# A change to a kernel

A Trainium2 kernel in raw Bass. Each change is traced through the code before it is run; then its result is given, and at the end why.

## The inputs

From the reference program:

~~~python
kernel_name = 'mk_cond_seq_d1_seqx_r4_7206e9'
~~~

The reference program's inputs, by name, type and shape:

~~~text
x: float32 [16, 256, 256]
cond_1024: float32 [16, 256]
L0_cond_W_ada: float32 [256, 256]
L0_cond_b_ada: float32 [256]
L0_cond_ln1_g: float32 [256]
L0_cond_ln1_b: float32 [256]
L0_cond_Wqkv: float32 [3072, 256]
L0_cond_qn_g: float32 [64]
L0_cond_qn_b: float32 [64]
L0_cond_kn_g: float32 [64]
L0_cond_kn_b: float32 [64]
L0_cond_Wout: float32 [256, 1024]
L0_cond_mlp_g: float32 [256]
L0_cond_mlp_b: float32 [256]
L0_cond_Wgate: float32 [8, 256]
L0_cond_fc1s: float32 [8, 1024, 256]
L0_cond_b1s: float32 [8, 1024]
L0_cond_fc2s: float32 [8, 256, 1024]
L0_cond_b2s: float32 [8, 256]
~~~

## The kernel

This version passes the check below. Parts that the changes do not touch are left out, as marked.

~~~python
import numpy as np
import concourse.bass as bass
from concourse import mybir
from contextlib import ExitStack
F32 = mybir.dt.float32
F32R = mybir.dt.float32r
BF16 = mybir.dt.bfloat16
I32 = mybir.dt.int32
U32 = mybir.dt.uint32
ALU = mybir.AluOpType
ACT = mybir.ActivationFunctionType
AX = mybir.AxisListType
P = 128
B, N, D = 16, 256, 256
H, HD = 16, 64
E, DD = 8, 1024
TOK = B * N
CAP = TOK // E
EPS = 1e-5
TT = N // P
DC = D // P
HC = DD // P
UNITS = H // 2
GU = UNITS // 2
GW = GU * 2 * HD
TILES = TOK // P
KT = CAP // P
ROW = D + E
BIG = 4096.0
BITS = 30
STEPS = BITS // 2
UPPER_STEPS = 7
UNROLLED = 4
NEWTON = 3
FIRST_LOOPED, LAST_LOOPED = 2, B - 2
CHUNKS = {(7, 0): ("q", 0), (7, 1): ("k", 0), (0, 0): ("q", 1), (0, 1): ("k", 1), (1, 0): ("v", 0), (1, 1): ("v", 1),
          (3, 0): ("q", 0), (3, 1): ("k", 0), (4, 0): ("q", 1), (4, 1): ("k", 1), (5, 0): ("v", 0), (5, 1): ("v", 1)}
ODD_STEPS = (0, 1, 7)
def group_of(b, hp):
    return b * 2 + (3 if hp == 7 else 1 if hp in ODD_STEPS else 2)
def batch_slots(b):
    cur, nxt, prv = 0 <= b < B, b + 1 < B, 1 <= b <= B
    out = [(hp, pos, name, "act") for (hp, pos), (name, _) in CHUNKS.items() if (cur if hp < 2 else nxt)]
    if prv:
        out += [(0, 2, "wout", "dve"), (6, 0, "tokT", "act"), (6, 1, "gate", "dve")]
    if nxt:
        out += [(1, 2, "xT", "act")]
    return sorted(out)
def make_counts():
    table, slots = {}, []
    totals = {}
    def hit(kind, b, key):
        totals[kind] = totals.get(kind, 0) + 1
        table[kind, b, key] = totals[kind]
    for b in range(-1, B + 1):
        cur, nxt, prv = 0 <= b < B, b + 1 < B, 1 <= b <= B
        for hp, pos, name, who in batch_slots(b):
            key = (hp, pos)
            hit("slot", b, key)
            hit(who, b, key)
            slots.append((b, key, who))
            if name in ("q", "k"):
                hit("chunk", b, key)
        for hp, live in ((0, cur or nxt), (4, nxt or prv)):
            if live:
                hit("newton", b, hp)
        for kind, live in (("x_loaded", nxt), ("xr_loaded", cur), ("tok_stored", prv)):
            if live:
# ... lines 69 to 76 left out
COUNTS = make_counts()
def through(kind, b, key):
    if isinstance(b, int):
        return COUNTS[kind, b, key]
    first, second = COUNTS[kind, FIRST_LOOPED, key], COUNTS[kind, FIRST_LOOPED + 1, key]
    step = second - first
    assert COUNTS[kind, LAST_LOOPED, key] == first + step * (LAST_LOOPED - FIRST_LOOPED)
    return b * step + (first - step * FIRST_LOOPED)
def bank_free(b, key):
    bi = b if isinstance(b, int) else FIRST_LOOPED + 1
    if ("free", bi, key) not in COUNTS:
        return None
    who, count = COUNTS["free", bi, key]
    if isinstance(b, int):
        return who, count
    who1, c1 = COUNTS["free", bi + 1, key]
    who0, c0 = COUNTS["free", bi - 1, key]
    assert who0 == who1 == who and c1 - count == count - c0
    return who, b * (c1 - count) + (count - (c1 - count) * bi)
def slot_bank(b, key):
    return COUNTS["bank", b if isinstance(b, int) else FIRST_LOOPED, key]
class Need:
    def __init__(self, eng):
        self.eng = eng
    def __call__(self, sem, count):
        if isinstance(count, int) and count <= 0:
            return
        self.eng.wait_ge(sem, count)
def over_batches(eng, batch):
    batch(-1, cur=False, nxt=True, prv=False)
    batch(0, cur=True, nxt=True, prv=False)
    batch(1, cur=True, nxt=True, prv=True)
    with eng.Fori(FIRST_LOOPED, LAST_LOOPED + 1) as b:
        batch(b, cur=True, nxt=True, prv=True)
    batch(B - 1, cur=True, nxt=False, prv=True)
    batch(B, cur=False, nxt=False, prv=True)
def build(nc, x, condT, w_adaT, vecs, w_qkvT, w_outT, w_gateT, experts, b2s, consts, out):
    ctx = ExitStack()
    with ctx:
        place = [ctx]
        def sb(name, shape, dt=F32):
            return place[0].enter_context(nc.sbuf_tensor(name, shape, dt))
        def ps(name, shape):
            return ctx.enter_context(nc.psum_tensor(name, shape, F32))
        def sem(name):
            return ctx.enter_context(nc.semaphore(name))
        rows_dram = nc.dram_tensor("rows_dram", [TOK, ROW], F32, kind="Internal").ap()
        NV = vecs.shape[1]
        NCON = consts.shape[1]
# ... lines 126 to 132 left out
        partno = con[:, 3 * P + 32:3 * P + 33]
        tileno = iota32
        AT = 3 * P + 33
        same_low_a = con[:, AT:AT + 8]
        same_tile = con[:, AT + 8:AT + 8 + 4 * KT]
        neg_ident = sb("neg_ident", [P, P], BF16)
        same_b = sb("same_b", [P, P], BF16)
        logit = sb("logit", [P, TILES, E])
        NH = 4 * GU * 2
        tok = sb("tok", [P, TT, D])
        xh2 = sb("xh2", [P, TT, D])
        var = sb("var", [P, NH + 4])
        var_half = sb("var_half", [P, NH + 4], I32)
        ny = sb("ny", [P, NH + 4])
        na = sb("na", [P, NH + 4])
        rstd = [sb(f"rstd{i}", [P, NH + 4]) for i in range(2)]
        bn = sb("bn", [P, 4, 6])
        held_v = sb("held_v", [P, 1])
        mv = sb("mv", [P, 4, 2])
        scope = ExitStack()
        place[0] = scope
        condT_sb = sb("condT_sb", [P, DC, B])
        sig = sb("sig", [P, DC, B])
        silu = sb("silu", [P, DC, B])
        wada_sb = sb("wada_sb", [P, DC, D])
        bias1 = sb("bias1", [P, DC, B])
        w_hi = sb("w_hi", [P, DC, 3 * H * HD], F32R)
# ... lines 160 to 163 left out
        wg_sb = sb("wg_sb", [P, DC, E])
        x_sb = sb("x_sb", [P, TT, D])
        xr_sb = sb("xr_sb", [P, TT, D])
        xh = sb("xh", [P, TT, D])
        hT = sb("hT", [P, DC, N])
        hT_hi = sb("hT_hi", [P, DC, N], F32R)
# ... lines 170 to 173 left out
        qn = [sb(f"qn{i}", [P, 4, GW]) for i in range(2)]
        ssum = sb("ssum", [P, NH])
        held_p = sb("held_p", [P, 4])
        V = [sb(f"V{i}", [P, TT, GW]) for i in range(2)]
# ... lines 178 to 183 left out
        m = [sb(f"m{i}", [P, 4], BF16) for i in range(2)]
        prob = [sb(f"prob{i}", [P, 2 * TT * N]) for i in range(2)]
        prob_sum = [sb(f"prob_sum{i}", [P, 2, N]) for i in range(2)]
        rec = sb("rec", [P, N])
# ... lines 188 to 193 left out
        NP = 2 * P
# ... lines 195 to 215 left out
        RA, RB = 32, 16
        AK = P // RB
# ... lines 218 to 281 left out
        normed = sem("normed")
        divided = sem("divided")
        qn_pool_ready = sem("qn_pool_ready")
        lo_ready = sem("lo_ready")
        k_split = sem("k_split")
        prob_summed = sem("prob_summed")
        o_split = sem("o_split")
        wo_ready = sem("wo_ready")
        slot_filled = sem("slot_filled")
        act_read = sem("act_read")
        dve_read = sem("dve_read")
        chunk_summed = sem("chunk_summed")
        rstd_ready = sem("rstd_ready")
        hT_split = sem("hT_split")
        qn_ready = sem("qn_ready")
        xh_ready = sem("xh_ready")
        xh2_ready = sem("xh2_ready")
        dve_step = sem("dve_step")
        free_sem = {"act": act_read, "dve": dve_read}
        class Chain:
            def __init__(self, eng, semaphore, base=0):
                self.eng, self.sem, self.base, self.n = eng, semaphore, base, 0
            def count(self):
                return self.base + self.n
            def base_loop(self, base):
                self.kept, self.base = self.base, self.base + base
            def base_end(self, base):
                self.base = self.kept + base
            def __call__(self, ins):
                self.n += 1
                ins.then_inc(self.sem, 1)
                self.eng.wait_ge(self.sem, self.count())
        logits_ready = sem("logits_ready")
        exp_done = sem("exp_done")
# ... lines 316 to 351 left out
        def raw_qk(g, c):
            return (prob[g][:, :] if c == 0 else qn[1][:, 2 * g:2 * g + 2, :].rearrange("p a n -> p (a n)")).rearrange("p (a n) -> p a n", a=2)
        def raw_v(c):
            return V[c][:, :, :].rearrange("p t n -> p (t n)")
        def split_qk(w, g, c):
            return w[:, c, 0:2 * H * HD].rearrange("p (a g n) -> p g a n", a=2, g=2)[:, g, :, :]
        def three_passes(psum, l_hi, l_lo, r_hi, r_lo, first, last):
            nc.tensor.matmul(psum, l_lo, r_hi, start=first, stop=False)
            nc.tensor.matmul(psum, l_hi, r_lo, start=False, stop=False)
            return nc.tensor.matmul(psum, l_hi, r_hi, start=False, stop=last)
        fc2_bank = (sc[:, 0:D], sc[:, 512:512 + D], av[:, 0:D], pq[:, 0:D])
        def over_experts(eng, expert):
            expert(0, 0, 0)
            expert(1, 0, 1)
            with eng.Fori(1, E // 2 - 1) as i:
                expert(i * 2, i, 0)
                expert(i * 2 + 1, i, 1)
            expert(E - 2, E // 2 - 1, 0)
            expert(E - 1, E // 2 - 1, 1)
        def w_lo_wait(eng, layer, e):
            if isinstance(e, int) and e == 0:
                eng.wait_ge((first_w1_lo_ready, first_w2_lo_ready)[layer - 1], 1)
            else:
                eng.wait_ge((w1_lo_ready, w2_lo_ready)[layer - 1], e)
        def is_last(e):
            return isinstance(e, int) and e == E - 1
        def next_pair(pair, par):
            return pair + 1 if par else pair
        def raw_w(par):
            return fcw[par][:, 0:W1], fcw[par][:, W1:W1 + W2]
        def flat(t):
            return t[:, :, :].rearrange("p a n -> p (a n)")
        def store_rows(sp, b):
            Need(sp)(xh2_ready, b)
            r = (rows_dram[bass.ds((b - 1) * N, N)] if not isinstance(b, int)
                 else rows_dram[(b - 1) * N:b * N])
            sp.dma_start(r[:, 0:D].rearrange("(t p) d -> p t d", p=P), xh2[:, :, :]).then_inc(row_out, 16)
        def phase23_sync(sp):
            need = Need(sp)
            sp.wait_ge(logits_ready, 1)
            sp.dma_start(b2_sb[:, :, :].rearrange("p e d -> p (e d)"),
                         b2s.rearrange("(o e) d -> o (e d)", o=1).to_broadcast([P, E * D])).then_inc(b2_in, 16)
            def load(e, par):
                src = experts[e] if isinstance(e, int) else experts[bass.ds(e, 1)].rearrange("o p n -> p (o n)")
                sp.dma_start(fcw[par][:, :], src[:, 0:W1 + W2]).then_inc(fc_in[par], 16)
            load(0, 0)
            load(1, 1)
            sp.dma_start(b1_sb[:, :, :], experts[:, :, W1 + W2:W1 + W2 + HC].rearrange("e p n -> p e n")).then_inc(b1_in, 16)
            sp.wait_ge(gates_ready, 1)
            sp.dma_start(rows_dram[:, D:ROW].rearrange("(t p) e -> p t e", p=P), gates[:, :, :]).then_inc(gates_out, 16)
            store_rows(sp, B)
            def expert(e, par):
                w_lo_wait(sp, 2, e)
                load(e + 2, par)
            expert(0, 0)
            expert(1, 1)
            with sp.Fori(1, E // 2 - 1) as i:
                expert(i * 2, 0)
                expert(i * 2 + 1, 1)
        def phase23_pool(pool):
            w1, w2 = raw_w(0)
            pool.wait_ge(w1_hi_ready, 1)
            nc.gpsimd.tensor_tensor(flat(w1_lo), w1, flat(w1_hi).bitcast(F32), ALU.subtract).then_inc(first_w1_lo_ready, 1)
            pool.wait_ge(w2_hi_ready, 1)
            nc.gpsimd.tensor_tensor(flat(w2_lo[0]), w2, flat(w2_hi[0]).bitcast(F32), ALU.subtract).then_inc(first_w2_lo_ready, 1)
            pool.wait_ge(index_ready, 1)
            pool.wait_ge(gates_out, 16)
            pool.wait_ge(row_out, B * 16)
            pool.wait_ge(tok_out, B * 16)
            def gather(e):
                par = e % 2
                if e >= 2:
                    pool.wait_ge(y_ready, (e - 1) * KT)
                for k in range(KT):
                    nc.gpsimd.indirect_dma_start(
                        out=got[par][:, k, :], out_offset=None, in_=rows_dram,
                        in_offset=bass.IndirectOffsetOnAxis(ap=index[:, e * KT + k:e * KT + k + 1].bitcast(U32), axis=0),
                        compute_op=ALU.bypass).then_inc(gathered[par], 16)
            gather(0)
            gather(1)
            for e in range(E):
                if e >= 1:
                    pool.wait_ge(scattered, 16 * KT * e)
                for k in range(KT):
                    pool.wait_ge(y_ready, e * KT + k + 1)
                    nc.gpsimd.indirect_dma_start(
                        out=out.rearrange("b n d -> (b n) d"),
                        out_offset=bass.IndirectOffsetOnAxis(ap=index[:, e * KT + k:e * KT + k + 1].bitcast(U32), axis=0),
                        in_=yout[e % 2][:, k, :], in_offset=None,
                        compute_op=ALU.add).then_inc(scattered, 16)
                if e + 2 < E:
                    gather(e + 2)
            pool.wait_ge(scattered, 16 * KT * E)
        def phase23_scalar(act):
            act.wait_ge(logits_ready, 1)
            nc.scalar.activation(gates[:, :, :], gates[:, :, :], ACT.Exp).then_inc(exp_done, 1)
            def split_w1(pair, par):
                act.wait_ge(fc_in[par], (pair + 1) * 16)
                nc.scalar.activation(flat(w1_hi), raw_w(par)[0], ACT.Copy).then_inc(w1_hi_ready, 1)
            def split_w2(par):
                nc.scalar.activation(flat(w2_hi[par]), raw_w(par)[1], ACT.Copy).then_inc(w2_hi_ready, 1)
            def tokens(e):
                act.wait_ge(g_transposed, e + 1)
                if not (isinstance(e, int) and e == 0):
                    act.wait_ge(gT_lo_ready, e)
                for dst in (gT_hi, gT):
                    for c in range(DC):
                        ins = nc.scalar.activation(dst[:, c, :], mx[:, c * CAP:(c + 1) * CAP], ACT.Identity,
                                                   bias=vec[:, MLP_B + c:MLP_B + c + 1], scale=vec[:, MLP_G + c:MLP_G + c + 1])
                ins.then_inc(gT_ready, 1)
            split_w1(0, 0)
            split_w2(0)
            tokens(0)
            act.wait_ge(b1_in, 16)
            def expert(e, pair, par):
                for hc in range(HC):
                    act.wait_ge(fc1_done, e * HC + hc + 1)
                    if not (isinstance(e, int) and e == 0 and hc < 2):
                        act.wait_ge(y_split, e * HC + hc - 1)
                    b1 = (b1_sb[:, e, hc:hc + 1] if isinstance(e, int) else flat(b1_sb)[:, bass.ds(e * HC + hc, 1)])
                    nc.scalar.activation(yT[:, hc % 2, :], ch[hc % 2][:, :], ACT.Gelu_apprx_tanh, bias=b1).then_inc(gelu_done, 1)
                if not is_last(e):
                    split_w1(next_pair(pair, par), 1 - par)
                    tokens(e + 1)
                    split_w2(1 - par)
            over_experts(act, expert)
# ... lines 478 to 483 left out
            def totals(step):
                pe.wait_ge(counted_ready, step)
                nc.tensor.matmul(av[:, 0:3], same_b[:, :], cnt[:, :], start=True, stop=True).then_inc(totals_ready, 1)
# ... lines 487 to 548 left out
        def phase23_vector(dve, chain, last_rows):
            V_ = nc.vector
# ... lines 551 to 553 left out
            top3 = top[:, :].rearrange("p (t o) -> p t o", o=1).to_broadcast([P, TILES, E])
            V_.tensor_tensor(gates[:, :, :], logit[:, :, :], top3, ALU.subtract).then_inc(logits_ready, 1)
            dve.wait_ge(exp_done, 1)
            chain(V_.tensor_reduce(top[:, :], gates[:, :, :], AX.X, ALU.add))
            chain(V_.reciprocal(top[:, :], top[:, :]))
            V_.tensor_tensor(gates[:, :, :], gates[:, :, :], top3, ALU.mult).then_inc(gates_ready, 1)
            V_.memset(zeros[:, :], 0.0)
            V_.tensor_copy(tile_b[:, :].rearrange("p (t e) -> p t e", e=E),
# ... lines 562 to 569 left out
            def search_step(of, totals):
                chain(V_.tensor_tensor(trial[:, :], bits[:, :], thr_i.to_broadcast([P, 3]), ALU.bitwise_or))
                for k in range(3):
                    ins = V_.tensor_scalar(hit[:, k, :], of, trial[:, k:k + 1].bitcast(F32), 0.0, ALU.is_ge, ALU.add, accum_out=cnt[:, k:k + 1])
                ins.then_inc(counted_ready, 1)
                chain(V_.tensor_scalar(bits[:, :], bits[:, :], 2, None, ALU.logical_shift_right))
                dve.wait_ge(totals_ready, totals)
                chain(V_.scalar_tensor_tensor(kept[:, 0:3], av[:, 0:3], CAP - 0.5, trial[:, :].bitcast(F32), ALU.is_ge, ALU.mult))
                chain(V_.tensor_reduce(kept[:, 3:4], kept[:, :], AX.X, ALU.max))
# ... lines 579 to 607 left out
            chain(V_.tensor_scalar(above[:, :, :], above[:, :, :], -BIG, BIG, ALU.mult, ALU.add))
            V_.tensor_tensor(rank[:, :, :], rank_a[:, :, :], above[:, :, :], ALU.add).then_inc(rank_ready, 1)
            dve.wait_ge(rank_transposed, 1)
            chain(V_.tensor_copy(rank_i[:, :], mx[:, 512:512 + NP]))
# ... lines 612 to 639 left out
            def low_part(lo, full, hi, ready):
                V_.tensor_tensor(lo, full, hi.bitcast(F32), ALU.subtract).then_inc(ready, 1)
            dve.wait_ge(gT_ready, 1)
            low_part(flat(gT_lo), flat(gT), flat(gT_hi), gT_lo_ready)
            def expert(e, pair, par):
# ... lines 645 to 657 left out
                for k in range(KT):
                    dve.wait_ge(fc2_done, e * KT + k + 1)
                    if k == 0 and not (isinstance(e, int) and e < 2):
                        dve.wait_ge(scattered, (e - 1) * (16 * KT))
                    b2 = b2_sb[:, e, :] if isinstance(e, int) else flat(b2_sb)[:, bass.ds(e * D, D)]
                    w = (got[par][:, k, D + e:D + e + 1] if isinstance(e, int) else got[par][:, k, bass.ds(e + D, 1)])
                    V_.tensor_tensor(ysum[:, k % 2, :], fc2_bank[k], b2, ALU.add).then_inc(fc2_read, 1)
                    dve.wait_ge(fc2_read, e * KT + k + 1)
                    V_.tensor_scalar(yout[par][:, k, :], ysum[:, k % 2, :], w, None, ALU.mult).then_inc(y_ready, 1)
            over_experts(dve, expert)
        POOL_CHUNKS = 1
        def times_rstd(eng, par, c):
            r = rstd[par][:, c * 8:(c + 1) * 8].rearrange("p (h o) -> p h o", o=1).to_broadcast([P, 8, HD])
            return eng.tensor_tensor(qn[par][:, c, :].rearrange("p (h d) -> p h d", d=HD),
                                     raw[:, c, :].rearrange("p (h d) -> p h d", d=HD), r, ALU.mult)
        def sync_batch(sp):
            need = Need(sp)
            def batch(b, cur, nxt, prv):
                if nxt and not (isinstance(b, int) and b < 0):
                    need(xh_ready, b + 1)
                    sp.dma_start(x_sb[:, :, :], x[bass.ds(b + 1, 1)].rearrange("o (t p) d -> p (o t) d", p=P)
                                 if not isinstance(b, int) else x[b + 1].rearrange("(t p) d -> p t d", p=P)).then_inc(x_in, 16)
                if prv:
                    need(dve_read, through("dve", b, (0, 2)))
                    dst = (out[bass.ds(b - 1, 1)].rearrange("o (t p) d -> p (o t) d", p=P)
                           if not isinstance(b, int) else out[b - 1].rearrange("(t p) d -> p t d", p=P))
                    sp.dma_start(dst, tok[:, :, :]).then_inc(tok_out, 16)
                if cur:
                    src = (x[bass.ds(b, 1)].rearrange("o (t p) d -> p (o t) d", p=P)
                           if not isinstance(b, int) else x[b].rearrange("(t p) d -> p t d", p=P))
                    sp.dma_start(xr_sb[:, :, :], src).then_inc(xr_in, 16)
                if prv and not (isinstance(b, int) and b == B):
                    store_rows(sp, b)
            return batch
        @block.sync
        def _(sp):
            sp.dma_start(x_sb[:, :, :], x[0].rearrange("(t p) d -> p t d", p=P)).then_inc(x_in, 16)
            sp.dma_start(con[:, :], consts).then_inc(con_in, 16)
            sp.dma_start(condT_sb[:, :, :], condT).then_inc(cond_in, 16)
            sp.dma_start(wada_sb[:, :, :], w_adaT).then_inc(cond_in, 16)
            sp.dma_start(vec[:, :], vecs).then_inc(cond_in, 16)
            for g in range(2):
                for c in range(DC):
                    src = w_qkvT[:, c, 0:2 * H * HD].rearrange("p (a g n) -> p g a n", a=2, g=2)[:, g, :, :]
                    sp.dma_start(raw_qk(g, c), src).then_inc(wqk_in[g][c], 16)
                if g == 0:
                    for c in range(DC):
                        sp.dma_start(raw_v(c), w_qkvT[:, c, 2 * H * HD:3 * H * HD]).then_inc(wv_in, 16)
            sp.dma_start(wo_sb[:, :, :], w_outT).then_inc(wsmall_in, 16)
            sp.dma_start(wg_sb[:, :, :], w_gateT).then_inc(wsmall_in, 16)
            over_batches(sp, sync_batch(sp))
            phase23_sync(sp)
        @block.gpsimd
        def _(pool):
            need = Need(pool)
            for i in range(2):
                nc.gpsimd.memset(q_hi[i][:, :, :].bitcast(F32), 0.0).then_inc(pads_ready, 1)
                nc.gpsimd.memset(q_lo[i][:, :, :].bitcast(F32), 0.0).then_inc(pads_ready, 1)
            nc.gpsimd.memset(ones[:, :], 1.0).then_inc(pads_ready, 1)
            for c in range(DC):
                pool.wait_ge(wv_hi_ready, c + 1)
                ins = nc.gpsimd.tensor_tensor(w_lo[:, c, 2 * H * HD:], raw_v(c), w_hi[:, c, 2 * H * HD:].bitcast(F32), ALU.subtract)
                ins.then_inc(w_lo_rest_ready, 1)
            for c in range(DC):
                pool.wait_ge(wqk_hi_ready, DC + c + 1)
                nc.gpsimd.tensor_tensor(split_qk(w_lo, 1, c), raw_qk(1, c), split_qk(w_hi, 1, c).bitcast(F32),
                                        ALU.subtract).then_inc(w_lo_rest_ready, 1)
            def split_wout(pair):
                pool.wait_ge(wsmall_in, 32)
                nc.gpsimd.tensor_copy(wo_hi[:, pair, :], wo_sb[:, pair, :]).then_inc(wo_ready, 1)
                pool.wait_ge(wo_ready, 2 * pair + 1)
                nc.gpsimd.tensor_tensor(wo_lo[:, pair, :], wo_sb[:, pair, :], wo_hi[:, pair, :].bitcast(F32), ALU.subtract).then_inc(wo_ready, 1)
            def batch(b, cur, nxt, prv):
                def normalise(hp, c):
                    par = 1 if hp == 0 else 0
                    g = b * 2 + (1 if hp == 0 else 2)
                    if c == 0:
                        need(rstd_ready, through("newton", b, hp))
                        need(qk_transposed, (g - 1) * GU)
                    ins = times_rstd(nc.gpsimd, par, c)
                    if c == POOL_CHUNKS - 1:
                        ins.then_inc(qn_pool_ready, 1)
                for hp in range(UNITS):
                    u = b * UNITS + hp
                    par = (hp + 1) % 2
                    if (cur and hp > 0) or (hp == 0 and prv):
                        need(prob_ready, u)
                        need(attended, u - 2)
                        pr = prob[(hp - 1) % 2][:, :].rearrange("p (h t n) -> p h t n", h=2, t=TT)
                        nc.gpsimd.tensor_tensor(prob_sum[(hp - 1) % 2][:, :, :], pr[:, :, 0, :], pr[:, :, 1, :], ALU.add).then_inc(prob_summed, 1)
                    if (cur and nxt) or (cur and hp < UNITS - 1) or (nxt and hp == UNITS - 1):
                        need(qk_evacuated, u + 2)
                        need(scored, u)
                        f, lo, hi = qkT[par], q_lo[par], q_hi[par]
                        nc.gpsimd.tensor_tensor(k_lo[par][:, :], f[:, N:2 * N], k_hi[par][:, :].bitcast(F32), ALU.subtract).then_inc(k_split, 1)
                        nc.gpsimd.tensor_tensor(lo[0:64, 0, :], f[0:64, 0:N], hi[0:64, 0, :].bitcast(F32), ALU.subtract)
                        need(k_split, u + 2)
                        nc.gpsimd.tensor_tensor(lo[64:128, 1, :], f[64:128, 0:N], hi[64:128, 1, :].bitcast(F32), ALU.subtract).then_inc(lo_ready, 1)
                        need(lo_ready, u + 2)
                        nc.gpsimd.tensor_tensor(held_p[:, 3:4], partno, partno, ALU.add)
                    if (cur and hp > 1) or (hp == 0 and prv):
                        for pair in ((hp - 2,) if hp else (UNITS - 2, UNITS - 1)):
                            need(normed, u - 1 if pair != UNITS - 1 else u)
                            nc.gpsimd.tensor_tensor(o_lo[:, pair, :], oT[pair % 2][:, :], o_hi[:, pair, :].bitcast(F32), ALU.subtract).then_inc(o_split, 1)
                    if hp == 1 and cur:
                        normalise(0, 0)
                    if hp == 5 and nxt:
                        normalise(4, 0)
                    if isinstance(b, int) and b == 0:
                        split_wout(hp)
            over_batches(pool, batch)
            phase23_pool(pool)
        @block.scalar
        def _(act):
            need = Need(act)
            act.wait_ge(cond_in, 48)
            nc.scalar.activation(sig[:, :, :], condT_sb[:, :, :], ACT.Tanh, scale=0.5).then_inc(tanh_done, 1)
            def weights_high(g):
                for c in range(DC):
                    act.wait_ge(w_centred, DC * g + c + 1)
                    nc.scalar.activation(split_qk(w_hi, g, c), raw_qk(g, c), ACT.Copy).then_inc(wqk_hi_ready, 1)
                if g == 0:
                    act.wait_ge(wv_in, DC * 16)
                    for c in range(DC):
                        nc.scalar.activation(w_hi[:, c, 2 * H * HD:], raw_v(c), ACT.Copy).then_inc(wv_hi_ready, 1)
            def chunk(b, hp, pos):
# ... lines 784 to 786 left out
                g = group_of(b, hp)
                need(slot_filled, through("slot", b, key))
                if name != "v":
                    c = 2 * t + pos
                    need(qn_ready if c >= POOL_CHUNKS else qn_pool_ready, g)
                    nc.scalar.activation(raw[:, c, :], bank[:, :], ACT.Copy)
                    need(chunk_summed, through("chunk", b, key) - 2)
                    nc.scalar.activation(sq[c % 2][:, :], bank[:, :], ACT.Square).then_inc(act_read, 1)
                else:
                    need(attended, (g - 1) * GU)
                    nc.scalar.activation(V[1 if hp in ODD_STEPS else 0][:, t, :], bank[:, :], ACT.Copy).then_inc(act_read, 1)
            def batch(b, cur, nxt, prv):
                for hp in range(UNITS):
                    u = b * UNITS + hp
                    par = (hp + 1) % 2
                    ahead = (cur and nxt) or (cur and hp < UNITS - 1) or (nxt and hp == UNITS - 1)
                    live = (hp, 0) in CHUNKS and (cur if hp < 2 else nxt)
                    if ahead:
# ... lines 805 to 823 left out
                    if hp == 6 and prv:
                        need(slot_filled, through("slot", b, (6, 0)))
                        nc.scalar.activation(tokT[:, :, :].rearrange("p c n -> p (c n)"),
                                             ch[slot_bank(b, (6, 0))][:, :], ACT.Copy).then_inc(act_read, 1)
# ... lines 828 to 833 left out
                    if hp == 1 and nxt:
                        need(slot_filled, through("slot", b, (1, 2)))
                        need(bias1_ready, 1)
                        need(hT_split, b + 1)
                        bank = ch[slot_bank(b, (1, 2))]
                        for c in range(DC):
                            bias = (bias1[:, c, b + 1:b + 2] if isinstance(b, int) else bias1[:, c, bass.ds(b + 1, 1)])
                            ins = nc.scalar.activation(hT[:, c, :], bank[:, c * N:(c + 1) * N], ACT.Identity,
                                                       bias=bias, scale=vec[:, LN1_G + c:LN1_G + c + 1])
                        ins.then_inc(act_read, 1)
            over_batches(act, batch)
            phase23_scalar(act)
        def rsqrt(chain, n, dst):
            v, y, a = var[:, 0:n], ny[:, 0:n], na[:, 0:n]
            half = var_half[:, 0:n]
            chain(nc.vector.tensor_scalar(half, v.bitcast(I32), 1, None, ALU.logical_shift_right))
            chain(nc.vector.tensor_scalar(y.bitcast(I32), half, -1.0, float(0x5F3759DF), ALU.mult, ALU.add))
            for r in range(NEWTON):
                chain(nc.vector.scalar_tensor_tensor(a, y, -0.5, y, ALU.mult, ALU.mult))
                chain(nc.vector.tensor_tensor(a, a, v, ALU.mult))
                if r < NEWTON - 1:
                    chain(nc.vector.scalar_tensor_tensor(y, a, 1.5, y, ALU.add, ALU.mult))
                else:
                    nc.vector.scalar_tensor_tensor(dst[:, 0:n], a, 1.5, y, ALU.add, ALU.mult).then_inc(rstd_ready, 1)
        @block.vector
        def _(dve):
            need = Need(dve)
            chain = Chain(dve, dve_step)
            nc.vector.memset(mv[:, :, :], 1.0)
            chain(nc.vector.memset(var[:, :], 1.0))
            def silu_of_condition():
                dve.wait_ge(tanh_done, 1)
                chain(nc.vector.scalar_tensor_tensor(sig[:, :, :], sig[:, :, :], 1.0, condT_sb[:, :, :], ALU.add, ALU.mult))
                nc.vector.tensor_scalar(silu[:, :, :], sig[:, :, :], 0.5, None, ALU.mult).then_inc(silu_ready, 1)
                dve.wait_ge(con_in, 16)
                nc.vector.tensor_scalar(neg_ident[:, :], ident, -1.0, None, ALU.mult).then_inc(consts_ready, 1)
                nc.vector.tensor_copy(same_b[:, :], same_expert).then_inc(consts_ready, 1)
            def shift():
                dve.wait_ge(shift_done, 1)
                for c in range(DC):
                    ins = nc.vector.tensor_scalar(bias1[:, c, :], av[:, c * B:(c + 1) * B], vec[:, B_ADA + c:B_ADA + c + 1],
                                                  vec[:, LN1_B + c:LN1_B + c + 1], ALU.add, ALU.add)
                ins.then_inc(bias1_ready, 1)
            def centre(g, c):
                w4 = raw_qk(g, c).rearrange("p a (h d) -> p (a h) d", d=HD)
                means = w_means[:, 2 * g + c, :]
                dve.wait_ge(wqk_in[g][c], 16)
                chain(nc.vector.tensor_reduce(means, w4, AX.X, ALU.add))
                chain(nc.vector.tensor_scalar(means, means, 1.0 / HD, None, ALU.mult))
                nc.vector.tensor_tensor(w4, w4, means.rearrange("p (h o) -> p h o", o=1).to_broadcast([P, 2 * GU * 2, HD]),
                                        ALU.subtract).then_inc(w_centred, 1)
            def first_low_parts():
                for c in range(DC):
                    dve.wait_ge(wqk_hi_ready, c + 1)
                    nc.vector.tensor_tensor(split_qk(w_lo, 0, c), raw_qk(0, c), split_qk(w_hi, 0, c).bitcast(F32),
                                            ALU.subtract).then_inc(w_lo_first_ready, 1)
            def row_stats(rows, at):
                for t in range(TT):
                    ins = nc.vector.bn_stats(bn[:, at + t, :], rows[:, t, :])
                ins.then_inc(dve_step, 1)
                chain.n += 1
                dve.wait_ge(dve_step, chain.count())
                nc.vector.memset(held_v[:, :], 0.0)
                for t in range(TT):
                    ins = nc.vector.bn_aggr(mv[:, at + t, :], bn[:, at + t, :])
                chain(ins)
            def token_rows(b):
                need(rstd_ready, through("newton", b, 4))
                need(row_out, (b - 1) * 16)
                for t in range(TT):
                    ins = nc.vector.tensor_scalar(xh2[:, t, :], tok[:, t, :], mv[:, 2 + t, 0:1],
                                                  rstd[0][:, NH + 2 + t:NH + 3 + t], ALU.subtract, ALU.mult)
                ins.then_inc(xh2_ready, 1)
            def last_rows():
                row_stats(tok, 2)
                chain(nc.vector.tensor_scalar(var[:, NH + 2:NH + 4], mv[:, 2:4, 1], EPS, None, ALU.add))
                rsqrt(chain, NH + 4, rstd[0])
                token_rows(B)
            def head_sums(b, hp, pos):
                name, t = CHUNKS[hp, pos]
                c = 2 * t + pos
                need(act_read, through("act", b, (hp, pos)))
                nc.vector.tensor_reduce(ssum[:, c * 8:(c + 1) * 8],
                                        sq[c % 2][:, :].rearrange("p (h d) -> p h d", d=HD), AX.X, ALU.add).then_inc(chunk_summed, 1)
            def batch(b, cur, nxt, prv):
                last_entry = isinstance(b, int) and b == B
                for hp in range(UNITS):
                    u = b * UNITS + hp
                    if hp == 1 and prv:
                        need(slot_filled, through("slot", b, (0, 2)))
                        need(xr_in, b * 16)
                        need(tok_out, (b - 1) * 16)
                        need(xh2_ready, b - 1)
                        nc.vector.tensor_tensor(tok[:, :, :].rearrange("p t d -> p (t d)"), ch[slot_bank(b, (0, 2))][:, :],
                                                xr_sb[:, :, :].rearrange("p t d -> p (t d)"), ALU.add).then_inc(dve_read, 1)
                    if isinstance(b, int) and b < 0 and hp == 2:
                        silu_of_condition()
                        centre(0, 0)
                        shift()
                        centre(0, 1)
                    if hp == 2 and nxt:
                        need(act_read, through("act", b, (1, 2)))
                        chain(nc.vector.tensor_copy(hT_hi[:, :, :], hT[:, :, :]))
                        nc.vector.tensor_tensor(hT_lo[:, :, :], hT[:, :, :], hT_hi[:, :, :].bitcast(F32), ALU.subtract).then_inc(hT_split, 1)
                    if isinstance(b, int) and b < 0 and hp == 2:
                        first_low_parts()
                    if isinstance(b, int) and b < 0 and hp in (3, 4):
                        centre(1, hp - 3)
                    if hp == 1 and nxt:
                        need(rstd_ready, through("newton", b, 0))
                        if cur:
                            need(slot_filled, through("slot", b - 1, (1, 2)))
                        for t in range(TT):
                            ins = nc.vector.tensor_scalar(xh[:, t, :], x_sb[:, t, :], mv[:, t, 0:1],
                                                          rstd[1][:, NH + t:NH + t + 1], ALU.subtract, ALU.mult)
                        ins.then_inc(xh_ready, 1)
                    if (cur and hp > 0) or (hp == 0 and prv):
                        need(attended, u)
                        need(divided, u - 1)
                        need(o_split, u - 2)
                        chain(nc.vector.reciprocal(rec[:, :], av[:, N:2 * N]))
                        o = oT[(hp - 1) % 2]
                        nc.vector.tensor_tensor(o[:, :], av[:, 0:N], rec[:, :], ALU.mult).then_inc(divided, 1)
                        need(divided, u)
                        if hp == 1 and prv:
                            need(slot_filled, through("slot", b, (0, 2)))
                        nc.vector.tensor_copy(o_hi[:, (hp - 1) % UNITS, :], o[:, :]).then_inc(normed, 1)
                    if hp == 0 and nxt:
                        need(x_in, (b + 2) * 16)
                        row_stats(x_sb, 0)
                    if hp in (0, 3, 4, 7) and (cur if hp < 2 else nxt):
                        head_sums(b, hp, 0)
                        head_sums(b, hp, 1)
                    if hp == 6 and prv:
                        need(slot_filled, through("slot", b, (6, 1)))
                        dst = (logit[:, (b - 1) * TT:b * TT, :].rearrange("p t e -> p (t e)") if isinstance(b, int)
                               else logit[:, :, :].rearrange("p t e -> p (t e)")[:, bass.ds((b - 1) * TT * E, TT * E)])
                        nc.vector.tensor_copy(dst, ch[slot_bank(b, (6, 1))][:, 0:TT * E]).then_inc(dve_read, 1)
                    if (cur and nxt) or (cur and hp < UNITS - 1) or (nxt and hp == UNITS - 1):
                        need(pre_scored, u + 2)
                        need(scored, u)
                        nc.vector.tensor_reduce(m[(hp + 1) % 2][:, :], mx[:, :].rearrange("p (a j) -> p a j", a=4),
                                                AX.X, ALU.max).then_inc(max_ready, 1)
                    if hp == 5 and prv and not last_entry:
                        token_rows(b)
                    if (hp == 1 and cur) or (hp == 5 and nxt):
                        g = b * 2 + (1 if hp == 1 else 2)
                        need(rstd_ready, through("newton", b, hp - 1))
                        need(qk_transposed, (g - 1) * GU)
                        for c in range(POOL_CHUNKS, 4):
                            ins = times_rstd(nc.vector, 1 if hp == 1 else 0, c)
                        ins.then_inc(qn_ready, 1)
                    if hp == 2 and prv and not last_entry:
                        need(dve_read, through("dve", b, (0, 2)))
                        row_stats(tok, 2)
                    if (hp == 0 and (cur or nxt)) or (hp == 4 and (nxt or prv) and not last_entry):
                        if cur if hp == 0 else nxt:
                            need(chunk_summed, through("chunk", b, (hp, 1)))
                            chain(nc.vector.tensor_scalar(var[:, 0:NH], ssum[:, :], 1.0 / HD, EPS, ALU.mult, ALU.add))
                        at = 0 if hp == 0 else 2
                        chain(nc.vector.tensor_scalar(var[:, NH + at:NH + at + 2], mv[:, at:at + 2, 1], EPS, None, ALU.add))
                        if hp == 0 and cur:
                            need(qn_pool_ready, b * 2)
                        if hp == 4 and (cur or nxt):
                            need(qn_pool_ready, b * 2 + 1)
                        rsqrt(chain, NH + at + 2, rstd[1 if hp == 0 else 0])
            per = 37
            def counted(b, cur, nxt, prv):
                before = chain.n
                if not isinstance(b, int):
                    chain.base = (b - FIRST_LOOPED) * per
                batch(b, cur, nxt, prv)
                if not isinstance(b, int):
                    assert chain.n - before == per, chain.n - before
                    chain.base = per * (LAST_LOOPED - FIRST_LOOPED)
            over_batches(dve, counted)
            phase23_vector(dve, chain, last_rows)
        @block.tensor
        def _(pe):
            need = Need(pe)
            pe.wait_ge(cond_in, 48)
            pe.wait_ge(silu_ready, 1)
# ... lines 1016 to 1021 left out
            def take_bank(b, key):
                free = bank_free(b, key)
                if free:
                    need(free_sem[free[0]], free[1])
                return ch[slot_bank(b, key)]
            def chunk(b, hp, pos):
# ... lines 1028 to 1039 left out
                for c in range(DC):
                    ins = three_passes(bank[:, :], hT_hi[:, c, t * P:(t + 1) * P], hT_lo[:, c, t * P:(t + 1) * P],
                                       w_hi[:, c, col:col + GW], w_lo[:, c, col:col + GW], c == 0, c == DC - 1)
                ins.then_inc(slot_filled, 1)
            def transposed(bank, rows):
                for c in range(DC):
                    for t in range(TT):
                        ins = nc.tensor.transpose(bank[:, c * N + t * P:c * N + (t + 1) * P], rows[:, t, c * P:(c + 1) * P], ident)
                ins.then_inc(slot_filled, 1)
            def batch(b, cur, nxt, prv):
                for hp in range(UNITS):
# ... lines 1051 to 1109 left out
                    if hp == 6 and prv:
                        bank = take_bank(b, (6, 1))
                        need(act_read, through("act", b, (6, 0)))
                        for t in range(TT):
                            for c in range(DC):
                                ins = nc.tensor.matmul(bank[:, t * E:(t + 1) * E], tokT[:, c, t * P:(t + 1) * P], wg_sb[:, c, :],
                                                       start=(c == 0), stop=(c == DC - 1))
                        ins.then_inc(slot_filled, 1)
                    if ahead:
                        need(hi_ready, u + 2)
# ... lines 1120 to 1126 left out
                    if hp == 0 and prv:
# ... lines 1128 to 1131 left out
                        for t in range(TT):
                            for pair in range(UNITS):
                                if t == 0 and pair == UNITS - 1:
                                    need(o_split, u)
                                ins = three_passes(bank[:, t * D:(t + 1) * D], o_hi[:, pair, t * P:(t + 1) * P], o_lo[:, pair, t * P:(t + 1) * P],
                                                   wo_hi[:, pair, :], wo_lo[:, pair, :], pair == 0, pair == UNITS - 1)
                        ins.then_inc(slot_filled, 1)
            over_batches(pe, batch)
            phase23_tensor(pe)
def kernel(**inputs):
# ... lines 1142 to 1144 left out
    def by_partition(w):
        return np.ascontiguousarray(w.reshape(-1, P, w.shape[-1]).transpose(1, 0, 2))
    def columns(v):
        return v.reshape(-1, P).T
# ... lines 1149 to 1172 left out
    aps = [nc.dram_tensor(k, v.shape, F32, kind="ExternalInput").ap() for k, v in arrays.items()]
    out = nc.dram_tensor("out", (B, N, D), F32, kind="ExternalOutput").ap()
# ... lines 1175 to 1178 left out
~~~

## The check

Each version is built for the chip and then run in the instruction-level simulator with its race detector on. The run must end, and the outputs must be finite and agree with the reference within bounds. A version can fail by a data race, a semaphore race, a deadlock, NaN or inf, wrong values, a read of memory that it has not written, or a refusal by the build. The simulator fills memory that was never written with NaN and refuses most reads of bytes that still belong to an earlier tile.

## Change 1, to the kernel above

~~~diff
--- before.py
+++ after.py
@@ -31,7 +31,6 @@
 STEPS = BITS // 2
 UPPER_STEPS = 7
 UNROLLED = 4
-NEWTON = 3
 FIRST_LOOPED, LAST_LOOPED = 2, B - 2
 CHUNKS = {(7, 0): ("q", 0), (7, 1): ("k", 0), (0, 0): ("q", 1), (0, 1): ("k", 1), (1, 0): ("v", 0), (1, 1): ("v", 1),
           (3, 0): ("q", 0), (3, 1): ("k", 0), (4, 0): ("q", 1), (4, 1): ("k", 1), (5, 0): ("v", 0), (5, 1): ("v", 1)}
@@ -142,9 +141,7 @@
         tok = sb("tok", [P, TT, D])
         xh2 = sb("xh2", [P, TT, D])
         var = sb("var", [P, NH + 4])
-        var_half = sb("var_half", [P, NH + 4], I32)
-        ny = sb("ny", [P, NH + 4])
-        na = sb("na", [P, NH + 4])
+        minus_half = sb("minus_half", [P, NH + 4])
         rstd = [sb(f"rstd{i}", [P, NH + 4]) for i in range(2)]
         bn = sb("bn", [P, 4, 6])
         held_v = sb("held_v", [P, 1])
@@ -291,6 +288,8 @@
         act_read = sem("act_read")
         dve_read = sem("dve_read")
         chunk_summed = sem("chunk_summed")
+        var_ready = sem("var_ready")
+        half_ready = sem("half_ready")
         rstd_ready = sem("rstd_ready")
         hT_split = sem("hT_split")
         qn_ready = sem("qn_ready")
@@ -414,6 +413,7 @@
             nc.gpsimd.tensor_tensor(flat(w1_lo), w1, flat(w1_hi).bitcast(F32), ALU.subtract).then_inc(first_w1_lo_ready, 1)
             pool.wait_ge(w2_hi_ready, 1)
             nc.gpsimd.tensor_tensor(flat(w2_lo[0]), w2, flat(w2_hi[0]).bitcast(F32), ALU.subtract).then_inc(first_w2_lo_ready, 1)
+            power(through("newton", B - 1, 4) + 1, NH + 4, rstd[0])
             pool.wait_ge(index_ready, 1)
             pool.wait_ge(gates_out, 16)
             pool.wait_ge(row_out, B * 16)
@@ -707,9 +707,15 @@
             sp.dma_start(wg_sb[:, :, :], w_gateT).then_inc(wsmall_in, 16)
             over_batches(sp, sync_batch(sp))
             phase23_sync(sp)
+        def power(count, n, dst):
+            Need(nc.gpsimd)(var_ready, count)
+            nc.gpsimd.tensor_tensor(dst[:, 0:n], var[:, 0:n], minus_half[:, 0:n], ALU.pow).then_inc(rstd_ready, 1)
         @block.gpsimd
         def _(pool):
             need = Need(pool)
+            nc.gpsimd.memset(minus_half[:, :], -0.5).then_inc(half_ready, 1)
+            pool.wait_ge(half_ready, 1)
+            power(through("newton", -1, 0), NH + 2, rstd[1])
             for i in range(2):
                 nc.gpsimd.memset(q_hi[i][:, :, :].bitcast(F32), 0.0).then_inc(pads_ready, 1)
                 nc.gpsimd.memset(q_lo[i][:, :, :].bitcast(F32), 0.0).then_inc(pads_ready, 1)
@@ -759,6 +765,10 @@
                         for pair in ((hp - 2,) if hp else (UNITS - 2, UNITS - 1)):
                             need(normed, u - 1 if pair != UNITS - 1 else u)
                             nc.gpsimd.tensor_tensor(o_lo[:, pair, :], oT[pair % 2][:, :], o_hi[:, pair, :].bitcast(F32), ALU.subtract).then_inc(o_split, 1)
+                    if hp == 1 and cur:
+                        power(through("newton", b, 0), NH + 2, rstd[1])
+                    if hp == 5 and (nxt or prv) and not (isinstance(b, int) and b == B):
+                        power(through("newton", b, 4), NH + 4, rstd[0])
                     if hp == 1 and cur:
                         normalise(0, 0)
                     if hp == 5 and nxt:
@@ -843,18 +853,6 @@
                         ins.then_inc(act_read, 1)
             over_batches(act, batch)
             phase23_scalar(act)
-        def rsqrt(chain, n, dst):
-            v, y, a = var[:, 0:n], ny[:, 0:n], na[:, 0:n]
-            half = var_half[:, 0:n]
-            chain(nc.vector.tensor_scalar(half, v.bitcast(I32), 1, None, ALU.logical_shift_right))
-            chain(nc.vector.tensor_scalar(y.bitcast(I32), half, -1.0, float(0x5F3759DF), ALU.mult, ALU.add))
-            for r in range(NEWTON):
-                chain(nc.vector.scalar_tensor_tensor(a, y, -0.5, y, ALU.mult, ALU.mult))
-                chain(nc.vector.tensor_tensor(a, a, v, ALU.mult))
-                if r < NEWTON - 1:
-                    chain(nc.vector.scalar_tensor_tensor(y, a, 1.5, y, ALU.add, ALU.mult))
-                else:
-                    nc.vector.scalar_tensor_tensor(dst[:, 0:n], a, 1.5, y, ALU.add, ALU.mult).then_inc(rstd_ready, 1)
         @block.vector
         def _(dve):
             need = Need(dve)
@@ -906,8 +904,8 @@
                 ins.then_inc(xh2_ready, 1)
             def last_rows():
                 row_stats(tok, 2)
-                chain(nc.vector.tensor_scalar(var[:, NH + 2:NH + 4], mv[:, 2:4, 1], EPS, None, ALU.add))
-                rsqrt(chain, NH + 4, rstd[0])
+                nc.vector.tensor_scalar(var[:, NH + 2:NH + 4], mv[:, 2:4, 1], EPS, None, ALU.add).then_inc(var_ready, 1)
+                need(rstd_ready, through("newton", B - 1, 4) + 1)
                 token_rows(B)
             def head_sums(b, hp, pos):
                 name, t = CHUNKS[hp, pos]
@@ -939,14 +937,6 @@
                         first_low_parts()
                     if isinstance(b, int) and b < 0 and hp in (3, 4):
                         centre(1, hp - 3)
-                    if hp == 1 and nxt:
-                        need(rstd_ready, through("newton", b, 0))
-                        if cur:
-                            need(slot_filled, through("slot", b - 1, (1, 2)))
-                        for t in range(TT):
-                            ins = nc.vector.tensor_scalar(xh[:, t, :], x_sb[:, t, :], mv[:, t, 0:1],
-                                                          rstd[1][:, NH + t:NH + t + 1], ALU.subtract, ALU.mult)
-                        ins.then_inc(xh_ready, 1)
                     if (cur and hp > 0) or (hp == 0 and prv):
                         need(attended, u)
                         need(divided, u - 1)
@@ -958,6 +948,14 @@
                         if hp == 1 and prv:
                             need(slot_filled, through("slot", b, (0, 2)))
                         nc.vector.tensor_copy(o_hi[:, (hp - 1) % UNITS, :], o[:, :]).then_inc(normed, 1)
+                    if hp == 1 and nxt:
+                        need(rstd_ready, through("newton", b, 0))
+                        if cur:
+                            need(slot_filled, through("slot", b - 1, (1, 2)))
+                        for t in range(TT):
+                            ins = nc.vector.tensor_scalar(xh[:, t, :], x_sb[:, t, :], mv[:, t, 0:1],
+                                                          rstd[1][:, NH + t:NH + t + 1], ALU.subtract, ALU.mult)
+                        ins.then_inc(xh_ready, 1)
                     if hp == 0 and nxt:
                         need(x_in, (b + 2) * 16)
                         row_stats(x_sb, 0)
@@ -987,17 +985,17 @@
                         need(dve_read, through("dve", b, (0, 2)))
                         row_stats(tok, 2)
                     if (hp == 0 and (cur or nxt)) or (hp == 4 and (nxt or prv) and not last_entry):
+                        need(rstd_ready, through("newton", b, hp) - 1)
                         if cur if hp == 0 else nxt:
                             need(chunk_summed, through("chunk", b, (hp, 1)))
                             chain(nc.vector.tensor_scalar(var[:, 0:NH], ssum[:, :], 1.0 / HD, EPS, ALU.mult, ALU.add))
                         at = 0 if hp == 0 else 2
-                        chain(nc.vector.tensor_scalar(var[:, NH + at:NH + at + 2], mv[:, at:at + 2, 1], EPS, None, ALU.add))
+                        nc.vector.tensor_scalar(var[:, NH + at:NH + at + 2], mv[:, at:at + 2, 1], EPS, None, ALU.add).then_inc(var_ready, 1)
                         if hp == 0 and cur:
                             need(qn_pool_ready, b * 2)
                         if hp == 4 and (cur or nxt):
                             need(qn_pool_ready, b * 2 + 1)
-                        rsqrt(chain, NH + at + 2, rstd[1 if hp == 0 else 0])
-            per = 37
+            per = 15
             def counted(b, cur, nxt, prv):
                 before = chain.n
                 if not isinstance(b, int):
~~~

### Trace

1. The diff, hunk by hunk.
- `NEWTON` goes.
- `var_half`, `ny` and `na` go. `minus_half` `[P, NH + 4]` F32 arrives, outside the inner `scope`.
- Two semaphores, `var_ready` and `half_ready`, arrive.
- `phase23_pool` gains `power(through("newton", B - 1, 4) + 1, NH + 4, rstd[0])`.
- `power` is defined: a GpSimd `tensor_tensor` with `ALU.pow` from `var` and `minus_half` into `rstd`, incrementing `rstd_ready`.
- The Pool block gains a memset, a wait and a first `power`. Its batch gains `power` at hp 1 and hp 5.
- `rsqrt` goes, and `last_rows` now signals `var_ready` and waits on `rstd_ready`.
- The `xh` block moves behind the `attended` block at hp 1.
- The variance block gains `need(rstd_ready, through("newton", b, hp) - 1)` and signals `var_ready`. `per` goes from 37 to 15.

2. Operands and space. NH = 4·4·2 = 32, so the new tile takes 144 bytes per partition and three such tiles leave; space shrinks. `var`, `minus_half` and `rstd` are all SBUF F32, so GpSimd touches no PSUM. The Trainium skill does not say whether `pow` is accepted in a GpSimd `TENSOR_TENSOR`; nothing printed rejects it. `power` is assigned in `build` before any block calls it, so the earlier closure `phase23_pool` resolves it.

3. First writers. `minus_half` is filled by the memset, and `pool.wait_ge(half_ready, 1)` follows. `var` is set to 1.0 through `chain`. At b = -1, hp 0, `cur` is false, so columns 32:34 are written and `var_ready` becomes 1; `power` reads 0:34. At hp 4, 0:32 and 34:36 are written, the latter from `mv` = 1.0 by memset, and `power` reads 0:36. No element is unwritten, zero or negative; EPS is added to every variance.

4. Counts. `make_counts` hits "newton" for (b,0) when `cur or nxt` and for (b,4) when `nxt or prv`. So b = -1 gives 1 and 2, b = 0 gives 3 and 4, b = 7 gives 17 and 18, b = 15 gives 33 and 34, and (16,4) gives 35.
DVE `var_ready`: 1, 2, 3, 4, up to 33 and 34, then 35 in `last_rows`, since `last_entry` skips (16,4).
Pool: explicit power(1), hp 5 of -1 gives 2, hp 1 and 5 of 0 give 3 and 4, hp 1 and 5 of 15 give 33 and 34, none at 16, then 34 + 1 = 35. Each semaphore has one engine incrementing it, in the same order.

5. `per`. `rsqrt` held 2 + 3·2 + 2 = 10 chained operations. With the chained `mv` addition that is 11, twice per batch, 22. 37 - 22 = 15. The assertion holds. After the loop, base 12·15 plus one traced trip covers 13 trips.

6. Can DVE overwrite `var` while Pool reads it? In the batches, `need(rstd_ready, newton - 1)` precedes both writes: at (7,0) it demands 16, at (7,4) it demands 17. In `last_rows` no such wait stands before the write of 34:36. The previous reader is power(34), and `token_rows(15)` at hp 5 waits for `through("newton", 15, 4)` = 34 on DVE. That wait closes it.

7. Can Pool overwrite `rstd` while DVE reads it? The `rstd[1]` readers are `xh` and `times_rstd` at hp 1; the next writer waits for `var_ready` of the following (b,0), an instruction later on DVE. The skill's SBUF/PSUM page "PSUM — Partial Sum Buffer" calls the VectorE queue strict FIFO. Every `times_rstd` loop also ends in `qn_ready`, which up to b = 14 ACT's chunk waits for, and `chunk_summed` comes back to DVE before the next variance. For `xh`, `xh_ready` leads PE to the transpose, ACT to `hT`, and DVE to `need(act_read, ...(1, 2))` at hp 2. For `rstd[0]`, `times_rstd` closes likewise. `token_rows` ends in `xh2_ready`, and `need(xh2_ready, b - 1)` at the next hp 1 precedes the next hp 4. For the final batch, b = 16 hp 1 asks for `xh2_ready` 15. All readers are complete before the next `var_ready`.

8. RAW and WAR on Pool. `normalise` waits for `rstd_ready` at newton(b, hp) before reading what `power` wrote, so the eight cores are joined. Its earlier read of the same `rstd` is covered by Pool's own waits on its later compute, `need(k_split, u + 2)` and `need(lo_ready, u + 2)`, which stand before the next `power` into that tile.

9. Removed waits. The chain after the `mv` addition went. Its `mv` input is rewritten only by later `row_stats`, behind a chained `bn_stats` wait and, before that, waits on `rstd_ready`, which follow `var_ready`. `var[:, 0:NH]` keeps its own chain before `var_ready` rises.

10. Deadlock at b = -1? Pool first waits for `var_ready` 1, which needs only `x_in` and DVE. The prologue then waits for `wqk_hi_ready` 4, fed by `centre(1, *)` at hp 3 and 4; before these DVE needs `rstd_ready` 1, already produced. At hp 4 it needs 1, at hp 5 it needs 2, from Pool's hp 5. ACT's chunks there have g = 0, so no `qn` wait. It advances.

11. Deadlock at hp 1, b = 7, u = 57? Pool must pass `prob_ready` 57, `attended` 55, `qk_evacuated` 59 and `scored` 57 before power(17). DVE waits for `attended` 57, then for `rstd_ready` 17, then writes `xh`. `prob_ready` 57 rests on maxima made at step 55, and `qk_evacuated` 59 concerns unit 58, of the group normalised at hp 5 of b = 6. Neither needs `xh`. Attention of unit 56 needs `prob_summed` 57, which Pool issues before `power`. The remaining question is whether PE's xT transpose stands before those; those PE lines are left out. The printed placement of `xT` as position 2, after the v chunks, and ACT's `hT` activation near the end of its step agree with a late transpose. The move itself puts `normed` ahead of the new Pool dependency, so O parts are not delayed.

12. Hp 5, u = 61. Pool's `o_lo` needs `normed` 60, and DVE has passed the `attended` block and `max_ready` before `token_rows` waits for 18. No cycle.

13. Phase 2. Pool's last `power` sits behind `w1_hi_ready` and `w2_hi_ready`, which need `logits_ready` and ACT. It sits before `index_ready`, `gates_out` and `row_out`. DVE's call of `last_rows` is unseen; if it follows `logits_ready`, DVE waiting for 35 is served without needing anything DVE still owes. `minus_half`, `var` and `rstd` lie outside `scope`, so phase 2 tiles do not reuse them.

14. Values. Three Newton steps and an F32 power of -0.5 both approximate the same reciprocal root closely; downstream use is unchanged.

15. Weighing. Counts, lifetimes and `per` agree. The riskiest new access is Pool's write of `rstd` beside DVE's readers, closed by `var_ready` after the returning `chunk_summed`, `act_read` and `xh2_ready` waits. What remains is a possible cycle through unseen PE order at hp 1 or the unseen call of `last_rows`, and the acceptance of `pow`. The forecast is a pass.

Verdict before the run: it passes the check (chance of passing: 79 in 100).

### Result

The version passed the check. It also gave the right result on a Trainium2 chip.

## Why change 1 passed

A near version deadlocked:

~~~text
DeadlockException: Deadlock detected!
simulate(): machine quiescent with 45 timeline(s) still parked — deadlock:
  core 0 I-172: parked on SemWait { wait: SyncWait { sync_type: semaphore, id: 119, ant_name: Some("wv_hi_ready"), wait_mode: sem_ge_imm, wait_value: Some(1), wait_reg: None }, receive_overhead_ns: 35 }
  core 0 I-1972: parked on SemWait { wait: SyncWait { sync_type: semaphore, id: 145, ant_name: Some("rstd_ready"), wait_mode: sem_ge_imm, wait_value: Some(1), wait_reg: None }, receive_overhead_ns: 7 }
[cut]
~~~

From that version to this one (the hunks that bear on the fault; 2 others are left out):

~~~diff
--- before.py
+++ after.py
@@ -716,4 +716,5 @@
             nc.gpsimd.memset(minus_half[:, :], -0.5).then_inc(half_ready, 1)
             pool.wait_ge(half_ready, 1)
+            power(through("newton", -1, 0), NH + 2, rstd[1])
             for i in range(2):
                 nc.gpsimd.memset(q_hi[i][:, :, :].bitcast(F32), 0.0).then_inc(pads_ready, 1)
@@ -765,5 +766,5 @@
                             need(normed, u - 1 if pair != UNITS - 1 else u)
                             nc.gpsimd.tensor_tensor(o_lo[:, pair, :], oT[pair % 2][:, :], o_hi[:, pair, :].bitcast(F32), ALU.subtract).then_inc(o_split, 1)
-                    if hp == 1 and (cur or nxt):
+                    if hp == 1 and cur:
                         power(through("newton", b, 0), NH + 2, rstd[1])
                     if hp == 5 and (nxt or prv) and not (isinstance(b, int) and b == B):
~~~

The most fragile point is start-up, where Pool now makes the `rstd` that DVE once made itself. At b = -1, DVE reaches `need(rstd_ready, through("newton", b, 0))`, a wait for 1, at hp 1. Only at hp 2 does it run `centre(0, 0)` and `centre(0, 1)`. ACT's `weights_high` waits on `w_centred` before the code that increments `wv_hi_ready`, and Pool's prologue waits for `wv_hi_ready` 1.

The near version first computed this `power` in Pool's batch at hp 1, behind that prologue. Its message shows both ends: I-172 parked on `wv_hi_ready` 1 (likely Pool's prologue) and I-1972 parked on `rstd_ready` 1 (likely DVE's `xh` wait). Pool needs ACT, ACT needs DVE, and DVE needs Pool.

The added `power(through("newton", -1, 0), NH + 2, rstd[1])` precedes the prologue. It needs only Pool's own `half_ready` and `var_ready` 1, which DVE raises at hp 0 after `x_in`. Narrowing the batch condition to `if hp == 1 and cur:` keeps b = -1 from computing it twice, so counts still run 1, 2, 3, 4 to 35. The rule comes from the code's wait graph; the printed part of the message shows two of the cycle's three waits, and ACT's wait on `w_centred` is read from the code. The earlier kernel was safe because `rsqrt` ran on DVE.

The trace in hindsight. The forecast was right. Step 10 decided it: it asked about start-up and closed it with `rstd_ready` 1 "already produced". It named the `wqk_hi_ready` waits but not the earlier `wv_hi_ready` 1 on which the near version parked; the same early `power` closes both.

Two statements in step 10 are false. "Pool first waits for `var_ready` 1": `pool.wait_ge(half_ready, 1)` comes first. "ACT's chunks there have g = 0": `group_of(-1, 7)` is -2 + 3 = 1, so the q and k chunks at hp 7 wait for `qn_ready` or `qn_pool_ready` 1, which the hp 5 work at b = -1 supplies.

Step 11's transpose order and step 13's `last_rows` call rested on left-out lines, and step 2 left `pow` open. The pass and the chip result settle all three for this version.

To carry over. When a computation moves to another engine, trace that engine's one-time prologue up to the first use: check that none of its waits depends on work the consumer does only after receiving the moved result.
